# A change to a kernel

A Trainium2 kernel in Tile. Each change is traced through the code before it is run; then its result is given, and at the end why.

## The inputs

From the reference program:

~~~python
kernel_name = 'mk_gnn_preln_d1_gnn_r8_1a4c0d'
_drawn_inputs = setup_inputs
def setup_inputs(seed: int=0):
    np.random.seed(seed)
    _w = jnp.asarray
    def _rec_inputs():
        import jax
        import jax.numpy as jnp
        _gk = jax.random.key(seed)
        x = -0.0005121 + 1.001 * jax.random.normal(jax.random.fold_in(_gk, 1), (6250, 64), jnp.float32)
        _s = jax.random.randint(jax.random.fold_in(_gk, 2), (100000,), 0, 6250, jnp.int32)
        _d = jax.random.randint(jax.random.fold_in(_gk, 3), (100000,), 0, 6250, jnp.int32)
        _loop = jnp.arange(6250, dtype=jnp.int32)
        src = jnp.concatenate([_s, _d, _loop])
        dst = jnp.concatenate([_d, _s, _loop])
        _o = jnp.argsort(dst, stable=True)
        src = src[_o]
        dst = dst[_o]
        edge_attr_64 = -8.16379e-05 + 0.999858 * jax.random.normal(jax.random.fold_in(_gk, 12), (206250, 64), jnp.float32)
        return (x, src, dst, edge_attr_64)
    x, src, dst, edge_attr_64 = _rec_inputs()
    def _L0_gnn_setup():
        import jax, jax.numpy as jnp
        import numpy as np
        N_NODES = 6250
        N_EDGES = 200000
        HID = 64
        key = jax.random.key(seed)
        ks = jax.random.split(key, 8)
        node_feat = jax.random.normal(ks[0], (N_NODES, HID), dtype=jnp.float32)
        edge_feat = jax.random.normal(ks[1], (N_EDGES, HID), dtype=jnp.float32)
        src = jax.random.randint(ks[2], (N_EDGES,), 0, N_NODES, dtype=jnp.int32)
        dst = jax.random.randint(ks[3], (N_EDGES,), 0, N_NODES, dtype=jnp.int32)
        s1 = 1.0 / np.sqrt(HID)
        s2 = 1.0 / np.sqrt(2 * HID)
        W1 = jax.random.uniform(ks[4], (HID, 2 * HID), jnp.float32, -s1, s1)
        b1 = jax.random.uniform(ks[5], (2 * HID,), jnp.float32, -s1, s1)
        W2 = jax.random.uniform(ks[6], (2 * HID, HID), jnp.float32, -s2, s2)
        b2 = jax.random.uniform(ks[7], (HID,), jnp.float32, -s2, s2)
        return {'node_feat': node_feat, 'edge_feat': edge_feat, 'src': src, 'dst': dst, 'W1': W1, 'b1': b1, 'W2': W2, 'b2': b2}
    _L0_gnn_all = _L0_gnn_setup()
    _L0_gnn_in = {k: v for k, v in _L0_gnn_all.items() if k in ('W1', 'b1', 'W2', 'b2')}
    del _L0_gnn_all
    return {'x': x, 'src': src, 'dst': dst, 'edge_attr_64': edge_attr_64, 'L0_gnn_W1': _L0_gnn_in['W1'], 'L0_gnn_b1': _L0_gnn_in['b1'], 'L0_gnn_W2': _L0_gnn_in['W2'], 'L0_gnn_b2': _L0_gnn_in['b2']}
def setup_inputs(seed=0):
    import zlib
    import numpy as np
    out = dict(_drawn_inputs(seed))
    spreads = {}
    factors = {'L0_gnn_b1': 7.07, 'L0_gnn_b2': 3.761}
    for name, (base, spread) in spreads.items():
        noise = np.random.default_rng([zlib.crc32(name.encode()), seed]).standard_normal(out[name].shape)
        drawn = base * np.exp(spread * noise) if base else spread * noise
        out[name] = jnp.asarray(drawn.astype(out[name].dtype))
    for name, factor in factors.items():
        out[name] = (out[name] * factor).astype(out[name].dtype)
    return out
~~~

## The kernel

This version passes the check below. Parts that the changes do not touch are left out, as marked.

~~~python
import struct
from contextlib import ExitStack
import concourse.bass as bass
import concourse.tile as tile
from concourse import mybir
from concourse.bass import ds
from concourse.masks import make_identity
from concourse._compat import with_exitstack
F32 = mybir.dt.float32
BF16 = mybir.dt.bfloat16
I32 = mybir.dt.int32
I16 = mybir.dt.int16
U8 = mybir.dt.uint8
F8 = mybir.dt.float8e5
F32R = mybir.dt.float32r
AF = mybir.ActivationFunctionType
OP = mybir.AluOpType
AX = mybir.AxisListType
PSUM = bass.MemoryType.PSUM
P = 128
N = 6250
E = 206250
D = 64
HID = 128
EPS = 1e-5
NP = 126
J = 8
G = -(-E // (P * J))
GN = 256
GB = 2
W = 42
CN = 42
JQ = 4
JP = 3
CT = JQ * JP
CE = CT * P
CQ = JP * P
QS = (0, 9, 20, 24)
WQ = 18
QP = 32
assert WQ <= QP and JQ * QP == 128 and QS[-1] + WQ == CN
WR = 64
WR_BITS = 6
ACOLS = N + W + WR
GP = 17
GA = G - GP
EA = GA * P * J
JL = 4
assert (E - (G - 1) * P * J) <= P * JL and J % JL == 0
HI = 49
LO_BITS = 7
DST_BITS = 13
V = 3
SLOTS = 127
NX = 14
BT = 84
# ... lines 57 to 87 stand in the diff
WPC = 64
TILES = (NW - 1) * BT + BTL
NWIN = TILES - NX
NS = NWIN * V
IC = -(-NWIN // P)
PC = -(-IC // 2)
FAR = 16383
assert N < FAR < 1 << 15
NC = NS // CN
CV = CN // V
assert NC * CN == NS and BN % CN == 0 and CV * V == CN and NX == CV
RC = P // JQ
NT = -(-NC // RC)
L1 = 256
NR = GN * P * J // L1 // P
Q1 = 64
QA = Q1 + P
assert Q1 % 32 == 0 and Q1 + 96 <= GA < QA
DUMP = N + 2
A8 = 8
WS = 4
WL = 2
WE = 4
MARK = 0x4300
DIGIT_BITS = 0x4200
ONE = 0x3c
# ... lines 114 to 125 stand in the diff
NEED_P = N - 31 * GP - 6
OPENING_US = 8.0
OPENING = 5
def four_bytes(byte):
    return struct.unpack("<f", bytes([byte] * 4))[0]
@with_exitstack
def gnn_kernel(ctx: ExitStack, tc: tile.TileContext, x, src_t, dst_t, dst_g, edge, w1, b1, w2, b2, out):
    nc = tc.nc
    start = [b * BN - (NX * V if b > SB else 0) for b in range(NW)] + [NS]
    while start[-1] < N:
        start.append(min(start[-1] + BN, N))
    NB = len(start) - 1
    pairs = [(start[b + 1] - start[b]) // 2 for b in range(NB)]
    assert max(pairs) == NP and 2 * sum(pairs) == N
    def nodes(b):
        return start[b + 1] - start[b]
    def columns_of_block(b):
        return BN if b < NW - 1 else BTL * V
    def block_of(n):
        b = min(n // STEPS, NW - 1)
        return b, n - b * STEPS
    consts = ctx.enter_context(tc.tile_pool(name="consts", bufs=1))
    dram = ctx.enter_context(tc.tile_pool(name="dram", bufs=1, space=bass.MemoryType.DRAM))
    ps = ctx.enter_context(tc.tile_pool(name="ps", bufs=2, space=PSUM))
    work = ctx.enter_context(tc.tile_pool(name="work", bufs=2))
    small = ctx.enter_context(tc.tile_pool(name="small", bufs=1))
    table = dram.tile([HI * P, D], F32, name="table")
    packed = dram.tile([QA * P * J, 1], I32, name="packed")
    packed_1 = dram.tile([(Q1 + 1) * P * J, 1], I32, name="packed_1")
    agg = consts.tile([P, ACOLS], F32, name="sums")
    h2 = consts.tile([P, HI, 2 * D], F32R, name="h2")
    kq = consts.tile([P, 2, R, 2, 2], BF16, name="kq")
    kv = consts.tile([P, R, 2, 2], BF16, name="kv")
    hotb = consts.tile([P, HOTS, HT, (WS + WL) * A8], I32, name="hotb")
    late = ctx.enter_context(tc.tile_pool(name="late", bufs=1))
    pools = [tc.tile_pool(name=n, bufs=1, reuse_waits="tile") for n in ("lists", "other")]
    pr = pools[0].__enter__()
    order = tc.manual_schedule()
    order.__enter__()
    firsts_i = small.tile([P, NR], I32, name="firsts_i")
    nc.sync.dma_start(firsts_i.unsqueeze(2), dst_g.rearrange("q h (r k) -> q (h r) k", k=L1)[:, :, 0:1])
    src = pr.tile([P, GA * J], I32, name="src")
    dstn = pr.tile([P, 2, P * J], I32, name="dstn")
    dst_rows = dst_g.rearrange("q h k -> (q h) k")
    nc.scalar.dma_start(src[:, :Q1 * J], src_t[:, :Q1 * J])
    nc.sync.dma_start(dstn[:Q1, 0], dst_rows[:Q1])
    firstp_i = small.tile([1, GP + GA % 2], I32, name="firstp_i")
    nc.scalar.dma_start(firstp_i.rearrange("o (q h k) -> o q h k", h=2, k=1),
                        dst_g[GA // 2:G // 2, :, 0:1].unsqueeze(0))
    xl = consts.tile([P, HI, D], F32, tag="x", name="xl")
    nc.gpsimd.memset(xl[:, HI - 1, :], 0.0)
    thirds = [(0, 16), (16, 32), (32, HI)]
    def load_x(k, queue):
        h0, h1 = thirds[k]
        h1 = min(h1, HI - 1)
        queue.dma_start(xl[:, h0:h1, :], x[h0 * P:h1 * P, :].rearrange("(h l) d -> l h d", l=P))
    nc.sync.dma_start(xl[:N % P, HI - 1, :], x[N - N % P:, :])
    for k in range(3):
        load_x(k, nc.sync)
    zero = small.tile([P, 1], F32, name="zero")
    nc.vector.memset(zero, 0.0)
    starts = small.tile([1, NT * RC], F32, name="starts")
    nc.vector.memset(starts, 0.0)
    ones = consts.tile([P, P], F32, name="ones")
    nc.vector.memset(ones, 1.0)
    onesb = small.tile([P, P], BF16, name="onesb")
    nc.vector.memset(onesb, 1.0)
    minus = pr.tile([P, P], BF16, name="minus")
    nc.vector.memset(minus, -1.0)
    root = small.tile([P, 1], F32, name="root")
    nc.scalar.activation(root, zero, AF.Sqrt)
    HW = V * P
    iota_hw = small.tile([P, IC + 1], F32, name="iota_hw")
    nc.gpsimd.iota(iota_hw, pattern=[[HW, IC + 1]], base=2 * P, channel_multiplier=0,
                   allow_small_or_imprecise_dtypes=True)
    iota_v = pr.tile([P, P], BF16, name="iota_v")
    nc.gpsimd.iota(iota_v, pattern=[[V, P]], base=2 * P - HW, channel_multiplier=0,
                   allow_small_or_imprecise_dtypes=True)
    nfirst = small.tile([P, IC], F32, name="nfirst")
    nc.gpsimd.iota(nfirst, pattern=[[HW, IC]], base=0, channel_multiplier=V,
# ... lines 206 to 220 left out
    for k, of in enumerate((1.0 - W, 0.5, WQ - 0.5)):
        nc.gpsimd.memset(edge_w[:, k:k + 1], of)
    needed = small.tile([1, GP], F32, name="needed")
    nc.gpsimd.iota(needed, pattern=[[31, GP]], base=NEED_P, channel_multiplier=0,
                   allow_small_or_imprecise_dtypes=True)
    begins_i = pr.tile([P, NC], I32, name="begins_i")
    nc.gpsimd.iota(begins_i, pattern=[[CV, NC]], base=P, channel_multiplier=-1)
    row_e = small.tile([1, JQ], F32, name="row_e")
    nc.gpsimd.iota(row_e, pattern=[[CQ, JQ]], base=0, channel_multiplier=0, allow_small_or_imprecise_dtypes=True)
    row_n = small.tile([1, RC, JQ], F32, name="row_n")
    for q in range(JQ):
        nc.gpsimd.iota(row_n[:, :, q], pattern=[[CN, RC]], base=QS[q], channel_multiplier=0,
# ... lines 233 to 247 left out
    squares_at, rows_at, junk_at = 0, HI * D, ACOLS - L1 // 2
    stat_at = rows_at + 11 * L1
    assert stat_at + 4 * HI <= junk_at
# ... lines 251 to 301 left out
    begins = small.tile([P, NC], F32, name="begins")
# ... lines 303 to 319 left out
        at = rows_at + i * L1 if i < 11 else squares_at + (i - 11) * L1
# ... lines 321 to 331 left out
    rel = consts.tile([P, NT * RC, JQ, JP], BF16, name="rel")
# ... lines 333 to 336 left out
    starts_i = small.tile([1, NC], I32, name="starts_i")
    cols = small.tile([P, NT + 1], F32, name="cols")
    cols_i = small.tile([P, NT], I32, name="cols_i")
    known = {}
    def chunk_starts(c0, c1, tag="po", bufs=1):
        px = ps.tile([P, GN], F32, tag=tag, name="pstart", bufs=bufs)
        for i in range(IC):
            a, z = max(-(-i * P // CV), c0), min(-(-(i + 1) * P // CV), c1)
            if a < z:
                nc.tensor.matmul(px[:1, a - c0:z - c0], first[:, i, 0:1], begins[:, a:z], start=True, stop=True)
        known["s", c0] = px
    def chunk_rows(c0, c1):
        px = known.pop(("s", c0))
        s = starts[:, c0:c1]
        nc.vector.tensor_scalar(s, px[:1, :c1 - c0], float(G * P * J - CE), None, op0=OP.min)
        nc.vector.tensor_copy(starts_i[:, c0:c1], s)
    def chunk_quarters(t0, t1):
        n = (t1 - t0) * RC
        assert n <= JP * RC
        quarters = late.tile([P, JP * RC, JQ], F32, tag="dstq", bufs=2, name="quarters")[0:1, :n]
        nc.vector.tensor_tensor(quarters, starts[:, t0 * RC:t1 * RC].unsqueeze(2).to_broadcast([1, n, JQ]),
                                row_e.unsqueeze(1).to_broadcast([1, n, JQ]), op=OP.add)
        known["q", t0] = quarters
    def chunk_columns(t0, t1, tag="po", bufs=1):
        px = ps.tile([P, NT + 1], F32, tag=tag, name="pcols", bufs=bufs)
        quarters = known.pop(("q", t0))
        rows = [(t, quarters[:, (t - t0) * RC:(t - t0 + 1) * RC, :]) for t in range(t0, t1)]
        if t0 == 0:
            rows.append((NT, row_n))
        for t, of in rows:
            nc.tensor.matmul(px[:, t:t + 1], of.rearrange("o c q -> o (c q)"), ones[0:1, 0:1], start=True, stop=True)
        known["t", t0] = px
    def chunk_index(t0, t1):
        px = known.pop(("t", t0))
        nc.vector.tensor_copy(cols_i[:, t0:t1], px[:, t0:t1])
        nc.vector.tensor_scalar(cols[:, t0:t1], px[:, t0:t1], -float(CN), float(CN * EA), op0=OP.mult, op1=OP.add)
        if t0 == 0:
            nc.vector.tensor_copy(cols[:, NT:], px[:, NT:])
# ... lines 375 to 379 left out
    def chunk_nodes(t):
        dst = dsts.pop(t)
        relq = dst.bitcast(F32)
        nc.vector.tensor_scalar(relq, dst, cols[:, NT:], float(CN * RC * t), op0=OP.subtract, op1=OP.subtract)
        nc.vector.scalar_tensor_tensor(relq, iota_q, cols[:, t:t + 1], relq, op0=OP.subtract, op1=OP.max)
        known["n", t] = relq
    def chunk_turn(t):
        relq = known.pop(("n", t)).rearrange("r (p k) -> r k p", k=JP)
        pt = ps.tile([P, JP, P], F32, tag="po", name="pdst", bufs=1)
        for k in range(JP):
            nc.tensor.transpose(pt[:, k, :], relq[:, k, :], ident)
        nc.scalar.activation(rel[:, t * RC:(t + 1) * RC].rearrange("p c q k -> p (c q) k"),
                             pt.rearrange("p k r -> p r k"), AF.Copy)
# ... lines 393 to 395 left out
    for b in range(NW):
        c0 = start[b] // CN
        c1 = c0 + nodes(b) // CN
        units += [(b, c, min(c1 - c, GB), i) for i, c in enumerate(range(c0, c1, GB))]
    assert sum(unit[2] for unit in units) == NC
    of_block = [[u for u, unit in enumerate(units) if unit[0] == b] for b in range(NW)]
    first_edges = {}
    def load_chunk(u, k):
# ... lines 404 to 406 left out
        if k == 0:
            first_edges[u] = nc.values_load_multi_w_load_instructions(
                starts_i[0:1, c:c + n], engines=[mybir.EngineType.SP], min_val=0, max_val=G * P * J - CE,
                skip_runtime_bounds_check_because="sums of edges before, at most that by a min")[1]
# ... lines 411 to 430 left out
        at = (i * GB + c) * D
# ... lines 432 to 444 left out
    def ring_runs(b, a, z):
        if b % 2 == 0:
            return [(a, z, a)]
        own = FRESH * SC
# ... lines 449 to 478 left out
    def sum_group(g, tiles):
# ... lines 480 to 488 left out
        to_add.append((g, sum_p))
# ... lines 490 to 495 left out
    stat = agg[:, stat_at:stat_at + 4 * HI].rearrange("p (k h) -> p k h", k=4)
# ... lines 497 to 531 left out
    def clear(k, n):
        c = start[SB + 1]
# ... lines 534 to 570 left out
        part, of = slice(e * P * JL // J, (e + 1) * P * JL // J), slice((G - 1) * J + e * JL, (G - 1) * J + (e + 1) * JL)
# ... lines 572 to 575 left out
        parts_of[g] = work.tile([P, J, D], F32, name="pfeat", bufs=ROWS)
# ... lines 577 to 583 left out
    def table_rows(index, tmp):
        nc.vector.tensor_scalar(tmp, index, LO_BITS, None, op0=OP.logical_shift_right)
        nc.vector.tensor_scalar(index, index, P - 1, None, op0=OP.bitwise_and)
        nc.vector.scalar_tensor_tensor(index, index, float(HI), tmp, op0=OP.mult, op1=OP.add)
    def find_groups():
# ... lines 589 to 601 left out
        code = late.tile([P, 3, 2, 2, P], I16, name="code")
# ... lines 603 to 633 left out
        code = unpacked[i]
# ... lines 635 to 640 left out
        code = unpacked.pop(i)
# ... lines 642 to 645 left out
    def in_ring(cols):
        for a, z, col in cols:
            while a < z:
                n = min(z - a, R - col % R)
                yield a, n, col % R
# ... lines 651 to 653 left out
        for a, n, at in in_ring(cols):
# ... lines 655 to 660 left out
        for a, n, at in in_ring(cols):
# ... lines 662 to 674 left out
    SX = (SB + 1) * BT - NX
    def columns(i):
        a, z = i * P, min(i * P + P, NWIN)
        mid = min(max(SX, a), z)
        return [(u - a, v - a, u + o) for u, v, o in ((a, mid, 0), (mid, z, NX)) if u < v]
    second_n = consts.tile([1, NX], I32, name="second_n")
    second_b = small.tile([NX, 1], F32, name="second_b")
# ... lines 682 to 703 left out
    def second_picks():
# ... lines 705 to 707 left out
        of = fl[:, 1:4, :].rearrange("p a i -> p i a")
# ... lines 709 to 712 left out
        pick = late.tile([P, IC, NX], F32, tag="part", name="pick")
        nc.vector.tensor_tensor(pick, rank.unsqueeze(2).to_broadcast([P, IC, NX]),
                                iota[:, 1:NX + 1].unsqueeze(1).to_broadcast([P, IC, NX]), op=OP.is_equal)
        flags["pick"], flags["of"] = pick, of
    def second_words():
        pick, of = flags["pick"], flags["of"]
        px = ps.tile([P, 3], F32, tag="po", name="pxn", bufs=1)
        for i in range(IC):
            nc.tensor.matmul(px[:NX, :], pick[:, i, :], of[:, i, :], start=(i == 0), stop=(i == IC - 1))
        flags["found"] = px
    def second_found():
        px = flags.pop("found")
        second_i = small.tile([NX, 1], I32, name="second_i")
        nc.vector.tensor_copy(second_i, px[:NX, 1:2])
        nc.vector.tensor_scalar(second_b, px[:NX, 0:1], float(V), None, op0=OP.subtract)
        second_d = small.tile([NX, 1], F32, name="second_d")
        nc.vector.tensor_copy(second_d, px[:NX, 2:3])
        flags["i"], flags["nodes"] = second_i, second_d
    def second_turn():
        pn = ps.tile([P, NX], F32, tag="po", name="psecond", bufs=1)
        nc.tensor.matmul(pn[:1, :], flags.pop("nodes"), ident[:NX, :NX], start=True, stop=True)
# ... lines 734 to 736 left out
    def second_fetch():
        queue.insert(0, (WORDS_US / 2, lambda: fetch_words(2 * PC, 1, NX, [flags.pop("i")[:, :]])))
# ... lines 739 to 743 left out
    def outside(k):
        over = ps.tile([P, 512], F32, tag="po", name="over", bufs=1)[:, :GP * J]
        nc.scalar.activation(over, rel_p.rearrange("p g j -> p (g j)"), AF.Relu, scale=1.0 if k else -1.0,
                             bias=edge_w[:, 0:1] if k else 0.0, accum_out=bad[:, k:k + 1])
    def inside_rel(n):
        part, k = divmod(n, 2)
        m = NC * CT // RP
        a = rel[:, :NC].rearrange("p c q k -> p (c q k)")[:, part * m:(part + 1) * m]
        over = ps.tile([P, 512], F32, tag="po", name="over", bufs=1)[:, :m]
        nc.scalar.activation(over, a, AF.Sign, scale=-1.0 if k else 1.0, bias=edge_w[:, 1 + k:2 + k],
                             accum_out=bad[:, 2 + n:3 + n])
# ... lines 755 to 766 left out
        nc.vector.tensor_scalar(found[:, 0:1], pb[:1, 0:1], 0.0, None, op0=OP.is_gt)
        nc.vector.tensor_scalar(found[:, 1:2], pb[:1, 1:2], float(EA), None, op0=OP.not_equal)
        nc.vector.tensor_scalar(found[:, 2:3], pb[:1, 2:3], 2.0 * EA, None, op0=OP.not_equal)
        nc.vector.tensor_reduce(found[:, 4:5], found[:, :4], AX.X, OP.add)
        nc.vector.tensor_copy(odd_i, found[:, 4:5])
    made = [0, 0]
    NSTEP = -(-TILES // ST)
    codes = {}
    hots = {}
    AHEAD = 2
    def encode(k):
        c, n = k * EB % R, min(EB, TILES - k * EB)
        at = work.tile([P, EB, 2, A8], BF16, name="at", bufs=1)
        of = work.tile([P, EB, 2, WE], BF16, name="of", bufs=1)
        for to, iota_k, m, key in ((at, iota_a, A8, kq[:, 0]), (of, iota_w, WE, kq[:, 1])):
            nc.vector.tensor_tensor(
                to[:, :n].rearrange("s i k (m o) -> s (i k) m o", o=2),
                iota_k.rearrange("s (m o) -> s m o", o=2).unsqueeze(1).to_broadcast([P, 2 * n, m // 2, 2]),
                key[:, c:c + n].rearrange("s i k o -> s (i k) o").unsqueeze(2).to_broadcast([P, 2 * n, m // 2, 2]),
                op=OP.is_equal)
        pairs_of = of[:, :n].rearrange("s i k (m o) -> s (i k) m o", o=2)
        nc.vector.tensor_tensor(pairs_of, pairs_of, kv[:, c:c + n].rearrange("s i k o -> s (i k) o").unsqueeze(2)
                                .to_broadcast([P, 2 * n, WE // 2, 2]), op=OP.mult)
        codes[k] = at, of
    def rows_of_tiles(j):
        if j * HT >= TILES or j in hots:
            return
        at, of = codes[j * HT // EB]
        o, n = j * HT % EB, min(HT, TILES - j * HT)
        hot = hotb[:, j % HOTS]
        for k, c, m in ((0, 0, WS), (1, WS * A8, WL)):
            nc.vector.tensor_tensor(
                hot[:SLOTS, :n, c:c + m * A8].rearrange("s i (w a) -> s i w a", a=A8),
                at[:SLOTS, o:o + n, k].unsqueeze(2).to_broadcast([SLOTS, n, m, A8]),
                of[:SLOTS, o:o + n, k, :m].unsqueeze(3).to_broadcast([SLOTS, n, m, A8]), op=OP.mult)
        hots[j] = hot.bitcast(F8)
    def count(n):
        t0 = (n - 1) * ST
        m = min(PAIR, TILES - t0)
        pc = ps.tile([P, 1024], F32, tag="pc", name="pc")
        for j in range(m):
            hot = hots[(t0 + j) // HT][:, (t0 + j) % HT]
            nc.tensor.matmul(pc[:, j * WPC:j * WPC + HI], hot[:, :P], hot[:, P:P + HI], start=True, stop=True)
        b, s = block_of(n - 1)
        of = pc.bitcast(U8).rearrange("p (m h k) -> p h m k", h=WPC, k=4)
        for u, v, c in ring_runs(b, s * SC, s * SC + m * V):
            to = ring[:, :, c:c + v - u].rearrange("p h (m k) -> p h m k", k=V)
            u, v = u // V - s * ST, v // V - s * ST
            ends = (0, FIRST, HI) if s == STEPS - 2 else (0, HI)
            mid = BANK if n > NSTEP - 4 else v
            done = []
            for h, z in zip(ends, ends[1:]):
                done.append(nc.scalar.activation(to[:, h:z, :mid - u], of[:, h:z, u:mid, :V], AF.Copy))
            if mid < v:
                for h, z in zip(ends, ends[1:]):
                    ins = nc.vector.tensor_copy(to[:, h:z, mid - u:], of[:, h:z, mid:v, :V])
                    for other in done:
                        tc.declare_no_dep(ins.ins, other.ins, reason="both read, in two banks, and write other columns")
    def products(b, a, z):
        if a == 0:
            pvs[b] = ps.tile([P, 512], F32, tag="pv", name="pv")[:, :columns_of_block(b)]
        c = ring_from(b)
        for h in range(a, z):
            nc.tensor.matmul(pvs[b], h2[:, h, :], ring[:, h, c:c + columns_of_block(b)], start=(h == 0), stop=(h == HI - 1))
    after = consts.tile([P, HI * D], F32, tag="x", name="after")
    XB = 4
    spare = {}
    at = [0]
    def cut(n):
        at[0] += n
        assert at[0] <= HI * D
        return after[:, at[0] - n:at[0]]
    kept = [(b, min(b + XB, NW), b // XB % 2) for b in range(0, NW, XB)] + [(NW, NB, 2)]
    xs = [cut(n * 2 * D)[:NP].rearrange("p (b k d) -> p b k d", b=n, k=2) for n in (XB, XB, NB - NW)]
    xs_of = {b: xs[slot][:, b - b0] for b0, b1, slot in kept for b in range(b0, b1)}
    hids = [cut(BN)]
    spare["sum_p"] = cut(GB * W).rearrange("p (b w) -> p b w", b=GB)
    spare["by_node"] = cut(BN // CN * D)
    tail = cut(NX * V)
    hids.append(spare["by_node"][:, :BN])
# ... lines 847 to 853 stand in the diff
        for a, z, c in at_columns(b, 0, n):
            to = agg[:, start[b] + a:start[b] + z]
            if b <= SB:
                nc.vector.tensor_copy(to, pv[:, c:c + z - a])
            else:
                nc.vector.tensor_tensor(to, to, pv[:, c:c + z - a], op=OP.add)
        if b == SB:
            for a, z, c in at_columns(b, n, n + NX * V):
                nc.vector.tensor_copy(tail[:, a - n:z - n], pv[:, c:c + z - a])
    def add_seconds(k):
        n = min(2, NX - k)
        node = nc.values_load_multi_w_load_instructions(
            second_n[0:1, k:k + n], engines=[mybir.EngineType.DVE], min_val=0, max_val=DUMP,
            skip_runtime_bounds_check_because="sums of a node's number and 0, at most DUMP by a min")[1]
        for j in range(n):
            to = agg[:, ds(node[j], V)]
            nc.vector.tensor_tensor(to, to, tail[:, (k + j) * V:(k + j + 1) * V], op=OP.add)
    def residual(g):
        b0, b1, slot = kept[g]
        assert all(b in stored for k in range(g) if kept[k][2] == slot for b in range(*kept[k][:2]))
        b = b0
        while b < b1:
            z = b + 1
            while z < b1 and pairs[z] == pairs[b]:
                z += 1
            to = xs[slot][:, b - b0:z - b0]
            if pairs[b] < NP:
                nc.vector.memset(to[pairs[b] // 64 * 64:], 0.0)
            nc.sync.dma_start(to[:pairs[b]], x[start[b]:start[z], :].rearrange("(b p k) d -> p b k d", p=pairs[b], k=2))
            b = z
    def add_b2(g):
        b0, b1, slot = kept[g]
        n = 2 * (b1 - b0)
        biased.update(range(b0, b1))
        to = xs[slot][:, :b1 - b0].rearrange("p b k d -> p (b k) d")
        nc.vector.tensor_tensor(to, to, b2s.unsqueeze(1).to_broadcast([NP, n, D]), op=OP.add)
    outs = {}
    stored = set()
    biased = set()
    def mlp_hidden(b, k=0):
        n = start[b + 1] - start[b]
        made[b >= NW] = start[b + 1]
        ph = ps.tile([P, BN], F32, tag="pc" if k else "po", name="ph", bufs=2 if k else 1)
        nc.tensor.matmul(ph[:, :n], w1s, agg[:, start[b]:start[b + 1]], start=True, stop=True)
        outs[b] = hids[k]
        nc.scalar.activation(outs[b][:, :n], ph[:, :n], AF.Relu, bias=b1s)
    def mlp_product(b, k=0):
        hid = outs[b]
        po = ps.tile([P, 2, D], F32, tag="pc" if k else "po", name="po", bufs=2 if k else 1)
        for k in range(2):
            nc.tensor.matmul(po[:pairs[b], k, :], hid[:, k:2 * pairs[b]:2], w2s, start=True, stop=True)
        outs[b] = po
    def mlp_add(b):
        assert b in biased
        y = xs_of[b][:pairs[b]]
        nc.vector.tensor_tensor(y, outs.pop(b)[:pairs[b]], y, op=OP.add)
    def mlp_store(b):
        stored.add(b)
        nc.sync.dma_start(out[start[b]:start[b + 1], :].rearrange("(p k) d -> p k d", k=2), xs_of[b][:pairs[b]])
    queue = []
    pool = [0.0]
    def fetch_h(g):
        if g not in parts_of:
            load_h(g)
        for j in range(tiles_of(g)):
            queue.append((GATHER_US, lambda j=j: gather(
                parts_of[g][:, j, :], table[:, :], src_p[:, (g - GA) * J + j:(g - GA) * J + j + 1], OP.add)))
        queue.append((0.0, lambda: fetched.setdefault(g, pool[0])))
    fetched = {}
    room = [OPENING]
    def pool_until(us):
        while queue and pool[0] <= us and (room[0] > 0 or not queue[0][0]):
            cost, f = queue.pop(0)
            pool[0] += cost
            room[0] -= round(cost / GATHER_US)
            f()
    def pair_ends(n):
        b, s = block_of(n)
        if 0 < b < NW - 1 and s in GATES:
            gate[0] = summed[0] if GATES[s] else gate[0]
            room[0] = GATES[s] + (MORE.get(b, 0) if s == max(GATES) else 0) if (b, s) != (NW - 2, max(GATES)) else 1 << 30
            pool[0] = max(pool[0], clock(n) + STEP_US)
    def features_h(g):
        read_bases(g, 1)
        sum_group(g, parts_of.pop(g))
        if g + ROWS < G:
            fetch_h(g + ROWS)
    fetch_pair(0)
    for i in range(5, 10):
        fetch_row(i)
    seek(2, 1)
    norm_var(0)
    src_turn(1)
    norm_var(1)
    firstp = small.tile([1, GP], F32, name="firstp")
    nc.vector.tensor_copy(firstp, firstp_i[:, GA % 2:])
    pe = ps.tile([P, GP], F32, tag="po", name="pe", bufs=1)
    nc.tensor.matmul(pe, ones[0:1, :], firstp, start=True, stop=True)
    norm_var(2)
    norm_root()
    seek(3, 1)
    src_copy(1)
    everything = packed.rearrange("(q k) o -> q (k o)", k=P * J)
    nc.sync.dma_start(everything[Q1:], dstn[:, 1])
    nc.sync.dma_start(everything[:Q1], dstn[:Q1, 0])
    seek(4, 2)
    norm_scale()
    nc.scalar.activation(row2, pe, AF.Copy)
    seek(6, 1)
    for f in unpack_pair(0):
        f()
    turn(0, P, columns(0))
    place(2, 5)
    chunk_starts(0, 2 * RC, "pc", 2)
    norm_h(0)
    turn_keys(1, P)
    chunk_rows(0, 2 * RC)
    chunk_quarters(0, 2)
    chunk_columns(0, 2, "pc", 2)
    encode(0)
    chunk_index(0, 2)
    fetch_dst(0)
    for i in range(10, IC):
        fetch_row(i)
    fetch_pair(2)
    fetch_dst(1)
    seek(7, 3)
    rows_of_tiles(0)
    pools[0].__exit__(None, None, None)
    ring = ctx.enter_context(pools[1]).tile([P, HI, (STEPS + FRESH) * SC], F32R, name="ring")
    turn_values(1, P)
    for q in range(2):
        key_copies(1, q, columns(1))
    value_powers(1, columns(1))
    rows_of_tiles(1)
    load(0)
    for k in range(1, 3):
        norm_h(k)
    src_hi = late.tile([P, GP * J], I32, tag="part", name="src_hi")
    table_rows(src_p, src_hi)
    load(1)
# ... lines 995 to 1018 stand in the diff
        before.setdefault(LOWERS[k], []).append(lambda k=k: split_lower(k))
    for n, f in zip(SECOND, (second_ends, second_flags, second_ranks, second_picks, second_words, second_found, second_fetch, second_turn, second_nodes)):
        (behind if f in (second_ends, second_ranks, second_words, second_turn) else before).setdefault(n, []).append(f)
    def deadline(c):
        return c // EB * EB // ST - EB // ST + AHEAD - 1
    turns = {}
    tops = {}
    def encoded(n):
        return ((n - AHEAD) * ST // EB + 2) * EB
    def unpack_later(steps, f):
        fs = []
        before.setdefault(steps[0], []).append(lambda: fs.extend(f()))
        for k, n in enumerate(steps):
            before.setdefault(n, []).append(lambda k=k: fs[k]())
    def turn_later(n, i, p, cols):
        for k, f in TURN:
            (turns if f in "kv" else tops).setdefault(n + k, []).append(
                {"k": lambda: turn_keys(i, p), "v": lambda: turn_values(i, p), "0": lambda: key_copies(i, 0, cols),
# ... lines 1037 to 1067 stand in the diff
    def at_step(step, f, *a):
        later.setdefault(step, []).append(lambda: f(*a))
    def mlp(m, n, late):
        for k, f in zip((0, late, late + 1, late + 2), (mlp_hidden, mlp_product, mlp_add, mlp_store)):
            at_step(n + k, f, m)
    for b in range(NW):
        n = b * STEPS
        for u, at_c, at_h in zip(of_block[b], FIRST_CHUNKS if b == 0 else CHUNKS if b < NW - 1 else LAST_CHUNKS, HOT_AT):
            at_step(n + (at_c[0] - 2 if b == 0 else at_h), chunk_hot, u)
            for c in range(units[u][2]):
                at_step(n + at_c[c], chunk_sum, u, c)
        if b < NW - 1:
            at_step(n + STEPS + TAKE[b > 0], take_sums, b)
            for u in of_block[b]:
                at_step(n + STEPS + PLACE[b > 0], chunk_place, u)
        else:
            at_step(NSTEP - 2, take_sums, b)
    h_next = GA
    def add_later(n):
        upto = h_next
        def f():
            add_sums()
            for m in range(NW + 1, NB):
                if (start[m + 1] + 30) * (E / N) <= upto * P * J and m not in queued:
                    queued.add(m)
                    ready.append(m)
        at_step(n, f)
    assert len(PART) == FRESH + 1
    for n in range(NSTEP):
        b, s = block_of(n)
        for f in tops.get(n, []) + before.get(n, []):
            f()
        if n % 2:
            count(n)
        if n % (HT // ST) == 0:
            rows_of_tiles(n // (HT // ST) + 1)
        if n % (EB // ST) == AHEAD and n // (EB // ST) * EB + EB < TILES:
            encode(n // (EB // ST) + 1)
        if b and 1 <= s < FRESH:
            products(b - 1, PART[s], PART[s + 1])
        if b and s == FRESH:
            add_products(b - 1)
            if b - 1 > SB:
                ready.append(b - 1)
        if n in SECONDS:
            k = SECONDS.index(n)
            add_seconds(2 * k)
            if 2 * k + 2 >= NX:
                ready[:0] = range(SB + 1)
        if s in LAYERS and ready:
            mlp(ready.pop(0), n, LAYERS[s])
        for f in later.pop(n, []) + turns.pop(n, []) + behind.get(n, []):
            f()
        pair_ends(n)
        if n >= 3:
            if s in (GROUPS if b < NW - 1 else LAST_GROUPS) and h_next < G and fetched.get(h_next, 1e9) + LAND_US <= clock(n + 2):
                group_hot(h_next)
                at_step(n + 2, features_h, h_next)
                h_next += 1
                add_later(n + 5)
            if n == 3:
                pool[0] = clock(n - 1) + OPENING_US
            pool_until(clock(n) + LAND_US)
    pool_until(2 * NSTEP * STEP_US)
    for n in sorted(later):
        for f in later[n]:
            f()
    add_sums()
    b = NW - 1
    ends = [m for m in range(NW + 1, NB) if m not in queued and
            (start[m + 1] + 30) * (E / N) <= h_next * P * J] + ready
    queued.update(ends)
    ends = sorted(ends + [m for m in range(NW, NB) if m not in queued])
    queued.update(ends)
    rest = range(h_next, G)
    for g in rest[:GB]:
        group_hot(g)
    def last_group(g):
        add_sums()
        if g >= h_next + GB:
# ... lines 1148 to 1161 left out
    whole, done, past = max(HI, sum(n for _, n in pieces)), 0, 0
    for f, n in pieces:
        f()
        past += n
        products(b, done, HI * past // whole)
        done = HI * past // whole
    products(b, done, HI)
# ... lines 1169 to 1171 left out
    assert b > SB and b in biased
# ... lines 1173 to 1177 left out
    for tag, bufs, p0, p1 in last:
# ... lines 1179 to 1181 left out
    for tag, bufs, p0, p1 in last:
# ... lines 1183 to 1192 left out
    with tc.If(odd > 0):
# ... lines 1194 to 1205 left out
            diag2 = work.tile([P, P, 2], F32, tag="pfeat", bufs=ROWS, name="diag2")
# ... lines 1207 to 1217 left out
            feat = work.tile([P, J, D], F32, tag="pfeat", bufs=ROWS, name="feat2")
            hsrc = work.tile([P, J, D], F32, tag="pfeat", bufs=ROWS, name="hsrc")
# ... lines 1220 to 1236 left out
                hot = work.tile([P, J, WR], F32, tag="pfeat", bufs=ROWS, name="hotr")
# ... lines 1238 to 1246 left out
        for b in range(NB):
            for g in range(len(kept)):
                if kept[g][0] == b:
                    residual(g)
                    add_b2(g)
            for f in (mlp_hidden, mlp_product, mlp_add, mlp_store):
                f(b)
def kernel(x, src, dst, edge_attr_64, L0_gnn_W1, L0_gnn_b1, L0_gnn_W2, L0_gnn_b2):
# ... lines 1255 to 1278 left out
    args = [nc.dram_tensor(f"in_{k}", a.shape, mybir.dt.from_np(a.dtype), kind="ExternalInput").ap()
            for k, a in arrays.items()]
    args.append(nc.dram_tensor("out_y", (N, D), F32, kind="ExternalOutput").ap())
# ... lines 1282 to 1285 left out
~~~

## The check

Each version is built for the chip and then run in the instruction-level simulator with its race detector on. The run must end, and the outputs must be finite and agree with the reference within bounds. A version can fail by a data race, a semaphore race, a deadlock, NaN or inf, wrong values, a read of memory that it has not written, or a refusal by the build. The simulator fills memory that was never written with NaN and refuses most reads of bytes that still belong to an earlier tile. Tile gives a tile its slot at its first write; tiles of one tag take their slots in the order in which the code first writes them, while other ready work may be reordered; a deadlock over slots is found when the kernel is built. The race detector takes semaphore waits and drains, with what follows from them, as order. Queue order serves between TensorE's matmuls and transposes, except in the row-tile case below; on another engine it does not order a compute instruction's write after an earlier compute instruction's read, whatever the distance. It also counts as data races, when nothing orders them, two engines on one PSUM bank and 32-partition quadrant, reads included; two matmuls from different row tiles of one tiling mode into one bank and quadrant; and two Pool instructions in which different Q7 cores both read or both write the same 16 partitions, the cores being counted from each operand's start partition. A wait on an engine's compute instruction covers its earlier compute instructions. Most reads of SBUF or PSUM bytes last written under another tensor's name are refused, padding included.

## Change 1, to the kernel above

~~~diff
--- before.py
+++ after.py
@@ -57,31 +57,31 @@
 BN = V * BT
 NW = 23
 SB = 3
-ST = 6
+ST = 7
 STEPS = BT // ST
-FRESH = 8
+FRESH = 6
 SC = ST * V
-TURNS = (13, 8, 3)
-UNPACK = (23, 22, 9, 8)
+TURNS = (11, 7, 2)
+UNPACK = (20, 19, 8, 7)
 TURN = ((0, "k"), (1, "0"), (2, "1"), (2, "v"), (3, "p"))
-UPPERS = (5, 7, 9)
-LOWERS = (11, 15, 17)
-CLEARS = (61, 47, 33, 19, 18)
-SECOND = (10, 11, 11, 12, 12, 14, 14, 20, 22)
-FIRST = 12
-PART = (0, 0, 12, 12, 24, 24, 36, 36, HI)
-CHUNKS = ((9, 9), (11, 11), (11, 11))
+UPPERS = (3, 5, 7)
+LOWERS = (10, 13, 15)
+CLEARS = (52, 40, 28, 16, 15)
+SECOND = (10, 11, 11, 12, 12, 13, 13, 17, 19)
+FIRST = 16
+PART = (0, 0, 16, 16, 32, 32, HI)
+CHUNKS = ((7, 7), (9, 9), (9, 9))
 FEATS = 6
-FIRST_CHUNKS = ((9, 9), (11, 11), (15, 15))
-LAST_CHUNKS = ((5, 5), (9, 9), (11, 11))
-HOT_AT = (3, 6, 10)
-TAKE = (4, 0)
-PLACE = (6, 3)
-GATES = {9: 1, 11: 5}
+FIRST_CHUNKS = ((8, 8), (10, 10), (13, 13))
+LAST_CHUNKS = ((5, 5), (7, 7), (9, 9))
+HOT_AT = (3, 5, 8)
+TAKE = (3, 0)
+PLACE = (4, 3)
+GATES = {7: 1, 9: 5}
 MORE = {5: 2, 7: 2, 8: 3}
 GROUPS = (1, 3)
 LAST_GROUPS = (1, 5)
-LAYERS = {10: 3, 5: 2}
+LAYERS = {8: 3, 4: 2}
 BANK = 8
 BTL = 84
 PAIR = 2 * ST
@@ -114,12 +114,12 @@
 TOP = 0x60
 HOTS = 3
 ROWS = 3
-EB = 36
-HT = 18
-R = 7 * EB
+EB = 42
+HT = 21
+R = 6 * EB
 assert EB % HT == 0 and HT % ST == 0 and 32 * WS == P and 32 * WL >= HI and STEPS % 2 == 0 and FRESH % 2 == 0
-HEAD_US = 1.7
-STEP_US = 1.04
+HEAD_US = 1.98
+STEP_US = 1.21
 GATHER_US = 2.0
 WORDS_US = 1.7
 LAND_US = 4.0
@@ -847,7 +847,7 @@
     hots_p = [cut(J * W) for _ in range(GB)]
     hids.append(hots_p[0][:, :BN])
     spare["hotp"] = [a.rearrange("p (j w) -> p j w", j=J) for a in hots_p]
-    SECONDS = [(SB + 1) * STEPS + FRESH + 1 + 4 * k for k in range(-(-NX // 2))]
+    SECONDS = [(SB + 1) * STEPS + FRESH + 1 + 3 * k for k in range(-(-NX // 2))]
     def add_products(b):
         pv = pvs.pop(b)
         n = nodes(b)
@@ -995,24 +995,24 @@
     load(2)
     before = {
         2: [lambda: [fetch_h(g) for g in range(GA, GA + ROWS)]],
-        5: [lambda: chunk_nodes(0)],
-        6: [lambda: chunk_turn(0)],
+        4: [lambda: chunk_nodes(0)],
+        5: [lambda: chunk_turn(0)],
         10: [lambda: place(7, 8)],
-        18: [find_groups],
-        87: [lambda: chunk_starts(2 * RC, NC)],
-        89: [lambda: chunk_rows(2 * RC, NC)],
-        90: [lambda: chunk_quarters(2, NT)],
-        60: [lambda: outside(0)],
-        74: [lambda: outside(1)],
-        102: [lambda: chunk_columns(2, NT)],
-        103: [lambda: chunk_index(2, NT)],
+        15: [find_groups],
+        75: [lambda: chunk_starts(2 * RC, NC)],
+        76: [lambda: chunk_rows(2 * RC, NC)],
+        77: [lambda: chunk_quarters(2, NT)],
+        51: [lambda: outside(0)],
+        63: [lambda: outside(1)],
+        87: [lambda: chunk_columns(2, NT)],
+        88: [lambda: chunk_index(2, NT)],
         (NW - 1) * STEPS + 2: [limits],
         (NW - 1) * STEPS + 4: [limits_found],
     }
     for k, n in enumerate(CLEARS):
         before.setdefault(n, []).append(lambda k=k: clear(k, len(CLEARS)))
     for n in range(2 * RP):
-        before.setdefault(106 + 14 * n, []).append(lambda n=n: inside_rel(n))
+        before.setdefault(92 + 12 * n, []).append(lambda n=n: inside_rel(n))
     behind = {n: [lambda i=n + 5: seek(i, 1)] for n in range(5, 10)}
     for k in range(3):
         behind.setdefault(UPPERS[k], []).append(lambda k=k: split_upper(k))
@@ -1037,31 +1037,31 @@
                  "1": lambda: key_copies(i, 1, cols), "p": lambda: value_powers(i, cols)}[f])
     for i in range(2, IC):
         c0, c1 = columns(i)[0][2], columns(i)[-1][2] + columns(i)[-1][1] - columns(i)[-1][0]
-        n = min((n for n in range(deadline(c0) + 1 - TURN[-1][0]) if n % STEPS in (TURNS if i > 2 else (6,)) and c1 - R <= encoded(n)),
+        n = min((n for n in range(deadline(c0) + 1 - TURN[-1][0]) if n % STEPS in (TURNS if i > 2 else (5,)) and c1 - R <= encoded(n)),
                 key=lambda n: (i > 2 and TURNS.index(n % STEPS), -n))
         if i > 1 and i % 2 == 0:
             steps = [n - k for k in (UNPACK if i > 2 else (4, 3, 2, 1))]
-            before.setdefault(max(steps[0] - 16, 3), []).append(lambda i=i: i > 2 and queue.insert(
+            before.setdefault(max(steps[0] - 14, 3), []).append(lambda i=i: i > 2 and queue.insert(
                 0, (WORDS_US * 2, lambda: fetch_pair(i))))
             unpack_later(steps, lambda i=i: unpack_pair(i))
         assert n <= (NW - 1) * STEPS + 7
         turn_later(n, i, P, columns(i))
-    n = 28
+    n = 24
     assert n + TURN[-1][0] <= deadline(SX)
     unpack_later([n - k for k in (4, 3, 2, 1)], lambda: unpack(2 * PC, 1, NX, second_b, NX))
     turn_later(n, 2 * PC, NX, [(0, NX, SX)])
     for t in range(1, NT):
-        n = 78 + 14 * t
+        n = 66 + 12 * t
         before.setdefault(n, []).append(lambda t=t: t > 1 and queue.insert(0, (GATHER_US, lambda: fetch_dst(t))))
-        n = 49 if t == 1 else 86 + 14 * t
+        n = 42 if t == 1 else 73 + 12 * t
         before.setdefault(n, []).append(lambda t=t: chunk_nodes(t))
-        before.setdefault(n + (3 if t == 1 else 2), []).append(lambda t=t: chunk_turn(t))
+        before.setdefault(n + 2, []).append(lambda t=t: chunk_turn(t))
     def clock(n):
         return n * HEAD_US if n < STEPS else STEPS * HEAD_US + (n - STEPS) * STEP_US
     for g in range(len(kept)):
-        n = 40 + 4 * g if g < 2 else 94 if kept[g][2] == 2 else XB * g * STEPS + 10
+        n = 34 + 4 * g if g < 2 else 80 if kept[g][2] == 2 else XB * g * STEPS + 8
         before.setdefault(n, []).append(lambda g=g: residual(g))
-        before.setdefault(min(n + (12 if g < 2 else 16), NSTEP - 1), []).append(lambda g=g: add_b2(g))
+        before.setdefault(min(n + (10 if g < 2 else 14), NSTEP - 1), []).append(lambda g=g: add_b2(g))
     ready = []
     queued = set()
     later = {}
~~~

### Trace

1. The diff, hunk by hunk.
   - Constants: `ST` 6→7, so `STEPS` = 84/7 = 12 and `SC` = 21. `FRESH` is 6. The step tables are rescaled, and `PAIR` is 14.
   - `EB`=42, `HT`=21, `R`=252, plus new clock figures. These touch `hotb`, `at`, `of`, `kq`, `kv`, `ring` and PSUM tag "pc".
   - `SECONDS`: spacing 3.
   - `before`: step numbers for chunk work, limits and `inside_rel`.
   - Placement of unpack and turn: `(6,)`→`(5,)`, 16→14, second words at `n = 24`, destination turns, residuals. These touch `code` in pool `late`, `kq`, `kv` and the Pool queue.

2. PSUM use in `count`. `m` = 14, so columns reach 13*64+49 = 881 of 1024. Tiles 0..7 lie in the first bank and 8..13 in the second, so `BANK = 8` still falls on the bank edge. The Trainium skill page on PSUM allows a matmul one bank, and each product of 49 columns stays in one. `NSTEP` = 1932/7 = 276, and the last `count(275)` takes tiles 1918..1931. In odd blocks the ring edge is `own = FRESH * SC` = 126 = 3*42, a whole number of pairs. This holds.

3. Is a hot row read before it is made, or after it is replaced? `rows_of_tiles(j)` is issued at n = 3(j-1), after that step's count.
   - `count(3)` reads tiles 14..27, hots 0 and 1, both made before the loop.
   - `count(9)` reads 56..69, hots 2 and 3, made at 3 and 6.
   - `count(15)` reads 98..111, hots 4 and 5, made at 9 and 12.
   - Hot j is last read by step 3j+3, and its slot is refilled at 3j+6.
   - `encode(k)` comes at 6k-4 and the first row that needs it at 6k-3.
   - At the end, 1932/21 = 92 and 1932/42 = 46 are exact.

   No gap appears.

4. Space. `hotb` grows by 3*3*48*4 = 1728 bytes, and `at` with `of` by 288. `ring` shrinks by 49*18*4 = 3528. The total falls wherever `ring` sets the peak; the other allocations in "lists" are left out. Nothing here points to an overflow.

5. Products and layers. `PART` has 7 entries, equal to `FRESH + 1`. Steps 1..5 take h ranges 0-16, none, 16-32, none, 32-49, covering all of HI. `SECONDS` = 4*12+6+1 = 55, 58, ... 73, seven steps for 14 nodes in pairs. Complete.

6. Does the Pool queue fetch second words before their unpack? `second_fetch` inserts at step 13. The opening room of 5 is spent at steps 5..9: pool starts at 3.96+8 = 11.96, and step 5 allows 13.9. The next room comes at that same step 13, where `second_fetch` also reopens `room`: pool 21.96, limit clock+4 = 28.97. The front entry costs 0.85 and pops at step 13. The unpack begins at 20, so the fetch is issued first.

7. Where does i = 2 land now? `columns(2)`: a = 256, z = 384, and `SX` = 4*84-14 = 322, so c0 = 256 and c1 = 336+62 = 398.
   - Deadline: 256//42 = 6, so 36-6+1 = 31. The range is 0..28.
   - n%12 == 5 leaves 5 and 17; 29 is one past the range.
   - `c1 - R` = 146: `encoded(5)` = 84 fails, and `encoded(17)` = 168 passes.

   So n = 17, with unpack stages at 13, 14, 15, 16. Under the old constants the deadline was 37, the range 0..34, and the choice n = 34, with stages at 30..33. The placement has moved ahead of the second words, whose stages are now 20..23 and formerly were 24..27. The order of the two unpacks is reversed.

8. Who still needs pair 2's unpacked words? `unpack_pair(2)` serves i = 2 and i = 3. For i = 3, c0 = 398 and c1 = 526. The deadline is 9*6-6+1 = 49, range 0..46, and `encoded(n)` ≥ 274 needs n ≥ 32. The preferred residue 11 gives n = 35. `turn_keys(3)` comes at 35 by `code = unpacked[i]`, and `turn_values(3)` at 37 by `code = unpacked.pop(i)`.

9. Which buffer is it? `code = late.tile([P, 3, 2, 2, P], I16, name="code")`, with `late` opened at `bufs=1`. One slot serves every tile of that name. The lines that fill it are left out, but the old schedule shows the stage.
   - Old i = 3 turned at 55..57.
   - Old pair 4 turned at 69, with stages at 46, 47, 60, 61 from `UNPACK`.

   With one slot, the first two stages could not write `code` before step 57, so the fill belongs to the last two. Old second words filled at 26 or 27 and were read to 30, before pair 2's fill at 32 or 33. That too fits a single slot.

10. The new sequence on that slot:
    - Pair 2 fills at 15 or 16.
    - i = 2 reads at 17 and 19.
    - The second words' last stages, at 22 or 23, first write a new `code` tile.
    - i = 3 reads pair 2's tile at 35 and 37.

    The write at 22 or 23 needs the slot released, and release depends on all accessors of pair 2's tile, including those at 35 and 37. `tc.manual_schedule()` is entered, so those readers stand behind the write in the written order. Later work in the loop, including the second words' turns at 24..27, also stands behind it. The write waits on reads that come after it: a cycle over the slot. No increased wait resolves it.

11. Could later pairs show the same? i = 4: c0 = 526, deadline 67, n = 59, stages 39, 40, 51, 52, after i = 3's last read at 37. i = 5 turns at 71. These are in order. The assertion `n + TURN[-1][0] <= deadline(SX)` is 27 ≤ 37, and the bound of 271 holds for i = 14, whose deadline is 253. None of the printed assertions fires before scheduling.

12. Weighing. The counts, banks, rows and fetches line up. The fault is the swap of unpack order: the residue 5 intended for step 29 misses the range by one and falls back to 17, so the single `code` slot is asked for while i = 3 still holds it. That is the same on every schedule, and a slot cycle is found when the kernel is built. The residual doubt is the unseen allocation site: a separate tile for the second words would remove it. The forecast is a deadlock.

Verdict before the run: it deadlocks (chance of passing: 10 in 100).

### Result

The version deadlocked.

~~~text
DeadlockException: Deadlock detected!
Tile code_1027 (needed by I-1128, InstTensorScalarPtr from kernel.py::610) is waiting for a slot of tag 'code' (without tag= or offset=, a tile's tag is its name) of pool 'late' (bufs=1); all of that tag's slots are held by code_764.
Tile pfeat_1272 (needed by I-1273, InstDMACopy from kernel.py::580) is waiting for a slot of tag 'pfeat' (without tag= or offset=, a tile's tag is its name) of pool 'work' (bufs=3); all of that tag's slots are held by pfeat_278, pfeat_280, pfeat_282.
If the tiles on a line above must be live at the same time, raise bufs= for their tag or give some of them another tag.
  line 1282, in kernel: with tile.TileContext(nc) as tc:
~~~

## Trying a fix

Step 10 found the cycle: code_1027 is the second words' tile, code_764 is pair 2's, held until i = 3 turns. Pair 2 must again fill after the second words' last read at 26. The pfeat line likely follows from the blocked order.

~~~diff
--- before.py
+++ after.py
@@ -1038,8 +1038,8 @@
     for i in range(2, IC):
         c0, c1 = columns(i)[0][2], columns(i)[-1][2] + columns(i)[-1][1] - columns(i)[-1][0]
-        n = min((n for n in range(deadline(c0) + 1 - TURN[-1][0]) if n % STEPS in (TURNS if i > 2 else (5,)) and c1 - R <= encoded(n)),
+        n = min((n for n in range(deadline(c0) + 1 - TURN[-1][0]) if n % STEPS in (TURNS if i > 2 else (4,)) and c1 - R <= encoded(n)),
                 key=lambda n: (i > 2 and TURNS.index(n % STEPS), -n))
         if i > 1 and i % 2 == 0:
-            steps = [n - k for k in (UNPACK if i > 2 else (4, 3, 2, 1))]
+            steps = [n - k for k in (UNPACK if i > 2 else (4, 4, 1, 1))]
             before.setdefault(max(steps[0] - 14, 3), []).append(lambda i=i: i > 2 and queue.insert(
                 0, (WORDS_US * 2, lambda: fetch_pair(i))))
~~~

Residue 4 selects n = 28, whose last turn at 31 meets the deadline. Pair 2's stages run at 24, 24, 27 and 27; the old pair 4 schedule shows that only the last two can fill code. The second words finish at 26, so the slot is free. The left-out stages might hold another buffer between 24 and 27, and the pfeat wait might be separate, but the old pair 4 stages already spanned a turn this way. Chance of passing: 80 in 100.

The patched version passed the check.

The patched version passes, so pair 2's fill at 27, behind the second words' last read at 26, removes the slot cycle, and the pfeat wait is gone with it. It was not run on a chip. The patch cures the fault for the check and gives up four separate unpack steps for i = 2. Which stages fill `code` was inferred around left-out lines; neither of the two changed lines was tested alone. A separate tag for the second words, at the price of space, is another place to mend.

## Why change 1 failed

Tile frees a slot only after all accessors of the tile that holds it. The tag has one slot, since `late` has `bufs=1`, and `manual_schedule` keeps the written order on each engine, so a tile's first write cannot stand ahead of the last read of the tile before it when that read stands behind work that waits for the write, as i = 3's reads do here behind the second words' turns.

Before the change, n = 34 put pair 2's stages at 30..33, with the last two, which by step 9's inference fill `code`, behind the second words' last read at 30.

On a chip. The build stops while the instructions are being ordered, so no program exists and nothing reaches a chip.

The trace in hindsight. Step 10 decided it, on the placements of steps 7 and 8. Recounted, n = 17, n = 35, n = 59 and the old n = 34, 55 and 69 all stand. Step 9 rested on left-out lines for which stage fills `code`, inferred from the old schedule; the patched version, which fills after 26 on that reading, agrees with it. The message settles step 12's open doubt about a separate tile for the second words as far as the tag goes: two `code` tiles compete for bufs=1. The pfeat wait was not foreseen; it disappeared with the `code` cycle, without an edit of its own.

To carry over. When step tables are rescaled, rerun any search that picks a step under a deadline: a residue that misses the range by one falls back a whole period, and can reverse two users of a one-slot tag.
